# Expert weight loading on the sync queue: one backing tensor, batched early loads, and paced late and overflow loads

A Trainium2 kernel in raw Bass, reviewed for correctness before it was run.

## The reference

~~~python
import numpy as np
import jax
import jax.numpy as jnp
def _softmax(x, axis=-1):
    return jax.nn.softmax(x, axis=axis)
def _gelu(x):
    return jax.nn.gelu(x, approximate=True)
def _silu(x):
    return jax.nn.silu(x)
def _sigmoid(x):
    return jax.nn.sigmoid(x)
def _layernorm(x, axis=-1, eps=1e-05):
    m = jnp.mean(x, axis=axis, keepdims=True)
    v = jnp.var(x, axis=axis, keepdims=True)
    return (x - m) / jnp.sqrt(v + eps)
def _scatter_add(tgt, idx, src, axis=0):
    return tgt.at[idx].add(src)
def _segment_sum(src, seg, n):
    return jax.ops.segment_sum(src, seg, n)
kernel_name = 'mk_prb_d1_jaxref_r8_c2dca7'
def setup_inputs(seed: int=0):
    np.random.seed(seed)
    _w = jnp.asarray
    def _L0_attn_setup():
        import math
        import jax, jax.numpy as jnp
        import numpy as np
        B, S, D, H = (1, 256, 256, 16)
        HD = D // H
        SCALE = HD ** (-0.5)
        EPS = 1e-05
        def _layernorm(y, w, b):
            mu = jnp.mean(y, -1, keepdims=True)
            var = jnp.mean((y - mu) ** 2, -1, keepdims=True)
            return (y - mu) * jax.lax.rsqrt(var + EPS) * w + b
        key = jax.random.key(seed)
        ks = jax.random.split(key, 8)
        std = D ** (-0.5)
        return {'x': jax.random.normal(ks[0], (B, S, D), jnp.float32), 'wq': jax.random.normal(ks[1], (D, D), jnp.float32) * std, 'wk': jax.random.normal(ks[2], (D, D), jnp.float32) * std, 'wv': jax.random.normal(ks[3], (D, D), jnp.float32) * std, 'wg': jax.random.normal(ks[4], (D, D), jnp.float32) * std, 'wo': jax.random.normal(ks[5], (D, D), jnp.float32) * std, 'ln_w': jnp.ones((D,), jnp.float32), 'ln_b': jnp.zeros((D,), jnp.float32)}
    _L0_attn_in = _L0_attn_setup()
    def _L0_ffn_setup():
        import jax, jax.numpy as jnp
        import numpy as np
        B, S, H = (1, 64, 256)
        I = 192
        E = 32
        K = 4
        SCALE = 1.8
        key = jax.random.key(seed)
        ks = jax.random.split(key, 9)
        init = lambda k, shape: jax.random.normal(k, shape, jnp.float32) * (1.0 / np.sqrt(shape[-1]))
        return {'x': jax.random.normal(ks[0], (B, S, H), jnp.float32), 'router_w': init(ks[1], (E, H)), 'router_b': jnp.zeros((E,), jnp.float32), 'gate_w': init(ks[2], (E, I, H)), 'up_w': init(ks[3], (E, I, H)), 'down_w': init(ks[4], (E, H, I)), 'shared_gate_w': init(ks[5], (I, H)), 'shared_up_w': init(ks[6], (I, H)), 'shared_down_w': init(ks[7], (H, I))}
    _L0_ffn_in = _L0_ffn_setup()
    _d = {'L0_attn_x': _L0_attn_in['x'], 'L0_attn_wq': _L0_attn_in['wq'], 'L0_attn_wk': _L0_attn_in['wk'], 'L0_attn_wv': _L0_attn_in['wv'], 'L0_attn_wg': _L0_attn_in['wg'], 'L0_attn_wo': _L0_attn_in['wo'], 'L0_attn_ln_w': _L0_attn_in['ln_w'], 'L0_attn_ln_b': _L0_attn_in['ln_b'], 'L0_ffn_router_w': _L0_ffn_in['router_w'], 'L0_ffn_router_b': _L0_ffn_in['router_b'], 'L0_ffn_gate_w': _L0_ffn_in['gate_w'], 'L0_ffn_up_w': _L0_ffn_in['up_w'], 'L0_ffn_down_w': _L0_ffn_in['down_w'], 'L0_ffn_shared_gate_w': _L0_ffn_in['shared_gate_w'], 'L0_ffn_shared_up_w': _L0_ffn_in['shared_up_w'], 'L0_ffn_shared_down_w': _L0_ffn_in['shared_down_w']}
    _x0 = _d['L0_attn_x']
    _d['L0_attn_x'] = jax.random.normal(jax.random.fold_in(jax.random.key(seed), 1), (2, 512, 256), dtype=_x0.dtype)
    del _x0
    return _d
def reference(L0_attn_x, L0_attn_wq, L0_attn_wk, L0_attn_wv, L0_attn_wg, L0_attn_wo, L0_attn_ln_w, L0_attn_ln_b, L0_ffn_router_w, L0_ffn_router_b, L0_ffn_gate_w, L0_ffn_up_w, L0_ffn_down_w, L0_ffn_shared_gate_w, L0_ffn_shared_up_w, L0_ffn_shared_down_w):
    def _L0_attn_ref(x, wq, wk, wv, wg, wo, ln_w, ln_b):
        import math
        import jax, jax.numpy as jnp
        import numpy as np
        B, S, D, H = (1, 256, 256, 16)
        HD = D // H
        SCALE = HD ** (-0.5)
        EPS = 1e-05
        def _layernorm(y, w, b):
            mu = jnp.mean(y, -1, keepdims=True)
            var = jnp.mean((y - mu) ** 2, -1, keepdims=True)
            return (y - mu) * jax.lax.rsqrt(var + EPS) * w + b
        bsz, seq_len, dim = x.shape
        def proj(w):
            return (x @ w.T).reshape(bsz, seq_len, H, HD).transpose(0, 2, 1, 3)
        q, k, v = (proj(wq), proj(wk), proj(wv))
        attn = jnp.einsum('bhid,bhjd->bhij', q, k) * SCALE
        gammas = 1.0 - jnp.exp(jnp.linspace(math.log(1 / 32), math.log(1 / 64), H)).astype(x.dtype)
        dist = jnp.arange(seq_len)[:, None] - jnp.arange(seq_len)[None, :]
        decay = gammas[:, None, None] ** jnp.abs(dist)[None]
        causal = (dist >= 0).astype(x.dtype)[None]
        scores = attn * (decay * causal)[None]
        y = jnp.einsum('bhij,bhjd->bhid', scores, v)
        y = y.transpose(0, 2, 1, 3).reshape(bsz, seq_len, dim)
        y = _layernorm(y, ln_w, ln_b)
        g = jax.nn.silu(x @ wg.T)
        return y * g @ wo.T
    def _L0_ffn_ref(x, router_w, router_b, gate_w, up_w, down_w, shared_gate_w, shared_up_w, shared_down_w):
        import jax, jax.numpy as jnp
        import numpy as np
        B, S, H = (1, 64, 256)
        I = 192
        E = 32
        K = 4
        SCALE = 1.8
        b, s, h = x.shape
        xf = x.reshape(-1, h).astype(jnp.float32)
        logits = xf @ router_w.T + router_b
        top_vals, top_idx = jax.lax.top_k(logits, K)
        rw = jax.nn.softmax(top_vals, axis=-1) * SCALE
        combine = jnp.einsum('tke,tk->te', jax.nn.one_hot(top_idx, E, dtype=xf.dtype), rw)
        g = jax.nn.silu(jnp.einsum('th,eih->tei', xf, gate_w))
        u = jnp.einsum('th,eih->tei', xf, up_w)
        routed = jnp.einsum('tei,ehi,te->th', g * u, down_w, combine)
        sg = jax.nn.silu(xf @ shared_gate_w.T)
        su = xf @ shared_up_w.T
        shared = sg * su @ shared_down_w.T
        return (routed + shared).reshape(b, s, h)
    x = L0_attn_x
    xn = _layernorm(x, axis=-1)
    x = x + _L0_attn_ref(xn, L0_attn_wq, L0_attn_wk, L0_attn_wv, L0_attn_wg, L0_attn_wo, L0_attn_ln_w, L0_attn_ln_b) + _L0_ffn_ref(xn, L0_ffn_router_w, L0_ffn_router_b, L0_ffn_gate_w, L0_ffn_up_w, L0_ffn_down_w, L0_ffn_shared_gate_w, L0_ffn_shared_up_w, L0_ffn_shared_down_w)
    return x
_drawn_inputs = setup_inputs
def setup_inputs(seed=0):
    import zlib
    import numpy as np
    out = dict(_drawn_inputs(seed))
    spreads = {'L0_attn_ln_w': (1.0, 0.2), 'L0_attn_ln_b': (0.0, 0.1), 'L0_ffn_router_b': (0.0, 0.1)}
    factors = {}
    for name, (base, spread) in spreads.items():
        noise = np.random.default_rng([zlib.crc32(name.encode()), seed]).standard_normal(out[name].shape)
        drawn = base * np.exp(spread * noise) if base else spread * noise
        out[name] = jnp.asarray(drawn.astype(out[name].dtype))
    for name, factor in factors.items():
        out[name] = (out[name] * factor).astype(out[name].dtype)
    return out
~~~

## The kernel before

This version passed the check below.

Parts that the change does not touch are left out, as marked.

~~~python
from contextlib import ExitStack
import numpy as np
import concourse.bass as bass
from concourse import mybir
F32 = mybir.dt.float32
BF16 = mybir.dt.bfloat16
U32 = mybir.dt.uint32
I32 = mybir.dt.int32
ALU = mybir.AluOpType
ACT = mybir.ActivationFunctionType
AX_X = mybir.AxisListType.X
P = 128
BATCH, SEQ, D = 2, 512, 256
TOK = BATCH * SEQ
NT = TOK // P
CPB = SEQ // P
KT = D // P
H, HD = 16, 16
HG = P // HD
SCALE = HD ** -0.5
EPS = 1e-5
E, TOPK, I = 32, 4, 192
I2 = I - P
RSCALE = 1.8
RSQRT_MAGIC = 0x5F3759DF
ROWS = TOK * TOPK
NA = NT * TOPK
MB = 3 * P
EW = KT * MB + D
PAIRS = E // 2
PW = 2 * EW + D
EARLY = 9
SUB = 32
SUBS = P // SUB
OW = KT * 2 * I + 2 * D
STATIC_O = 4
MAX_O = (TOPK * (TOK - P) // SUB) // SUBS
NB = E + MAX_O
O_BASE = (5, 8, 11, 14)
O_HOME = (0, 3 * PW, 6 * PW, 0)
O_FREES = (2, 5, 8, None)
O_LATER = 3 * PW
RING = 8
AHEAD = 4
YRING = 4
T_RANK, T_INVERT, T_EXPERT = 1, 4, 5
DVE_PARTS, POOL_TILES = (((1, 0, D), (2, 0, D)), ((4, 0, D), (5, 0, D)), ((7, 0, D // 2), (7, D // 2, D))), (0, 3, 6)
TOTAL_ORDER = (1, 2, 0, 4, 5, 3, 6, 7)
WARM_UP = 16
CT = 32
C_ID = 0
C_BM = C_ID + P
C_QD = C_BM + P
C_KD = C_QD + KT * P
C_GC = C_KD + H
C_PM = C_GC + KT
C_IO = C_PM + 2
C_PI = C_IO + P
C_FILL = C_PI + 1
C_TK = C_FILL + 1
C_LT = C_TK + NA
C_EB = C_LT + P
C_ED = C_EB + E
C_END = C_ED + E
def head_of_slot(s):
    r, g, par = s // 4, s // 2 % 2, s % 2
    return HG * g + 2 * r + par
def constants():
    gammas = (1.0 - np.exp(np.linspace(np.log(1 / 32), np.log(1 / 64), H)).astype(np.float32)).astype(np.float64)
    i = np.arange(P)
    c = np.zeros((P, C_END))
    c[:, C_ID:C_ID + P] = np.eye(P)
    c[:, C_BM:C_BM + P] = i[:, None] // HD == i[None, :] // HD
    for g in range(KT):
        row_gamma = gammas[HG * g + i // HD]
        c[:, C_QD + g * P:C_QD + (g + 1) * P] = SCALE * row_gamma[:, None] ** (i[None, :] + 1)
        c[:, C_GC + g] = row_gamma ** P
    c[:, C_KD:C_KD + H] = gammas[None, :] ** (P - 1 - i[:, None])
    for par in range(2):
        c[:, C_PM + par] = i // HD % 2 == par
    c[:, C_IO:C_IO + P] = i[None, :]
    c[:, C_PI] = i
    c[:, C_FILL] = ROWS + P + i
    for t in range(NT):
        for k in range(TOPK):
            c[:, C_TK + t * TOPK + k] = 1 + k * NT + t
    c[:, C_LT:C_LT + P] = i[:, None] < i[None, :]
    e = np.arange(E)
    c[:, C_EB:C_EB + E] = P * e[None, :]
    c[:, C_ED:C_ED + E] = E * P - P - P * e[None, :]
    dist = i[None, :] - i[:, None]
    decay = np.zeros((P, H, P))
    for s in range(H):
        decay[:, s] = np.where(dist >= 0, SCALE * gammas[head_of_slot(s)] ** np.maximum(dist, 0), 0.0)
    return c.astype(np.float32), decay.reshape(P, H * P).astype(np.float32)
def token_blocks():
    seq = [("P", 0), ("P", 1)]
    for p in range(PAIRS):
        if p + 1 < PAIRS:
            seq += [("P", 2 * p + 2), ("P", 2 * p + 3)]
        if p in O_BASE:
            seq.append(("O", O_BASE.index(p)))
    return seq
SEQ_X = token_blocks()
AT = {b: k for k, b in enumerate(SEQ_X)}
COLUMN = [n if kind == "P" else E + n for kind, n in SEQ_X]
X_ORDER = [b for b in SEQ_X if b[0] == "O" or b[1] % 2 == 0]
X_AT = {b: k for k, b in enumerate(X_ORDER)}
def build(nc, x, consts, decay, w_router, w_qkvg, w_out, w_sgu, w_sd1, w_sd2, lnwb, rbias, w_exp, w_ovf, w_ovf2, xn_rows, y_rows, out):
    with ExitStack() as ctx:
        def sb(name, shape, dt=F32):
            return ctx.enter_context(nc.sbuf_tensor(name, shape, dt))
        def sem(name):
            return ctx.enter_context(nc.semaphore(name))
        w_early = sb("w_early", [P, EARLY * PW])
        arena = sb("arena", [P, 21650])
        used = [0]
        def early(*shape, dt=F32):
            n = int(np.prod(shape)) * mybir.dt.size(dt) // 4
            ap = arena[:, used[0]:used[0] + n]
            used[0] += n
            assert used[0] <= arena.shape[1]
            if dt != F32:
                ap = ap.bitcast(dt)
            if len(shape) == 2:
                ap = ap.rearrange("p (a b) -> p a b", a=shape[0])
            return ap
        def pair_weights(p):
            return w_early[:, p * PW:(p + 1) * PW] if p < EARLY else arena[:, (p - EARLY) * PW:(p - EARLY + 1) * PW]
        x_sb = sb("x_sb", [P, NT, D])
        cst = sb("cst", [P, C_END])
        rw = sb("rw", [P, NA])
        codes = sb("codes", [P, NB, 2], U32)
        eid_row = sb("eid_row", [1, P + 1], I32)
        vz = early(2, H * CT)
        xnT = early(KT, TOK)
        dec = early(H * P)
        wqkvg = early(KT, 4 * D)
        st = early(H * P)
        xn = st.rearrange("p (t d) -> p t d", t=NT)
        wo = early(KT, D)
        wsgu = early(KT, 2 * I)
        wsd1 = early(D)
        lnw = early(D)
        lnb = early(D)
        wr = early(KT, E)
        rb = early(E)
        qk = early(2, 4 * P)
        qeo = early(2, 2 * KT * P)
        qd = early(2, KT * P)
        v = early(2, D)
        wsd2 = early(D)
        stats = early(NT, 6)
        mv = early(NT, 2)
        rstd = early(NT)
        var = early(NT)
        newton = early(NT)
        half_v = early(NT)
        gate = early(3, D)
        ktok = early(D)
        state = early(KT * P)
        pmask = early(KT * P)
        ystats = early(6)
        ymv = early(2)
        yrstd = early(1)
        yn = early(2, D)
        z1 = early(D)
        z = early(2, D)
        sgs = early(I)
        hs = early(2, I)
        yT = early(KT * P)
        zT = early(KT * P)
        hT1 = early(P)
        hT2 = early(P)
        logits = early(NT, E)
        top = early(NT, 8)
        topi = early(NT, 8, dt=U32)
        topf = early(NT, TOPK)
        ex = early(NT, TOPK)
        exs = early(NT)
# ... lines 181 to 203 left out
        eid = early(1)
        xg_mem = sb("xg_mem", [P, RING * D])
        xg = xg_mem[:, :].rearrange("p (a b) -> p a b", a=RING)
        pos_hot = xg_mem[:, :].bitcast(BF16).rearrange("p (a b) -> p a b", a=NA)
        xb_mem = sb("xb_mem", [P, 5 * KT * P])
        xbT = xb_mem[:, 0:4 * KT * P].rearrange("p (a b) -> p a b", a=2)
        xbO = xb_mem[:, 4 * KT * P:5 * KT * P]
        blk_hot = xb_mem[:, 0:NA * NB // 2].bitcast(BF16).rearrange("p (a b) -> p a b", a=NA)
        y_mem = sb("y_mem", [P, YRING * D])
        ysb = y_mem[:, :].rearrange("p (a b) -> p a b", a=YRING)
        prod = y_mem[:, 0:NA * E].rearrange("p (a b) -> p a b", a=NA)
        h_mem = sb("h_mem", [P, 12 * P + 2 * I + 2 * P])
        blk_code = h_mem[:, 0:NA * NB].bitcast(BF16).rearrange("p (a b) -> p a b", a=NA)
        silA = h_mem[:, 0:2 * P].rearrange("p (a b) -> p a b", a=2)
# ... lines 218 to 222 left out
        hTO = h_mem[:, 10 * P:12 * P]
        gidx = sb("gidx", [P, 1], U32)
        sidx = sb("sidx", [P, 1], U32)
        back = w_early[:, 0:NA * D].rearrange("p (t k d) -> p t k d", t=NT, k=TOPK)
        bank = [ctx.enter_context(nc.psum_tensor(f"bank{i}", [P, 512], F32)) for i in range(8)]
        ps_tr, ps_qk, ps_vg, ps_sg, ps_s0, ps_s1, ps_y, ps_po = bank
# ... lines 229 to 266 left out
        trb_ps = sem("trb_ps")
        trb_sb = sem("trb_sb")
        o_ps = sem("o_ps")
        res_sb = sem("res_sb")
        out_done = sem("out_done")
        xn_out = sem("xn_out")
        we_in = [sem(f"we_in{p}") for p in range(PAIRS)]
        wo_in = [sem(f"wo_in{j}") for j in range(STATIC_O)]
        ones_sb = sem("ones_sb")
        pool_cst = sem("pool_cst")
        soft_in = sem("soft_in")
        soft_ex = sem("soft_ex")
        mask_sb = sem("mask_sb")
        rank_ps = sem("rank_ps")
        rank_sb = sem("rank_sb")
        hot_sb = sem("hot_sb")
        inv_ps = sem("inv_ps")
        inv_sb = sem("inv_sb")
        eid_ps = sem("eid_ps")
        eid_in = sem("eid_in")
        eid_sb = sem("eid_sb")
        codes_in = sem("codes_in")
        pool_go = sem("pool_go")
        tok_in = [sem(f"tok_in{i}") for i in range(RING)]
        xt_ps = sem("xt_ps")
        xt_sb = sem("xt_sb")
        gu_ps = sem("gu_ps")
        sil_sb = sem("sil_sb")
        h_sb = sem("h_sb")
        dn_ps = sem("dn_ps")
        ys_sb = sem("ys_sb")
        sent = [sem(f"sent{i}") for i in range(YRING)]
        og_ps = sem("og_ps")
        osil_sb = sem("osil_sb")
        oh_sb = sem("oh_sb")
        oht_ps = sem("oht_ps")
        oht_sb = sem("oht_sb")
        od_ps = sem("od_ps")
        l_idx = sem("l_idx")
        l_tok = sem("l_tok")
        l_w = sem("l_w")
        l_xt = sem("l_xt")
        l_xb = sem("l_xb")
        l_og = sem("l_og")
        l_sil = sem("l_sil")
        l_h = sem("l_h")
        l_ht = sem("l_ht")
        l_hb = sem("l_hb")
        l_od = sem("l_od")
        l_y = sem("l_y")
        l_sent = sem("l_sent")
        l_end = sem("l_end")
        l_turn = sem("l_turn")
        back_in = [sem(f"back_in{i}") for i in range(NT)]
        wtd_sb = sem("wtd_sb")
        tot_sb = [sem(f"tot_sb{i}") for i in range(NT)]
        block = ctx.enter_context(nc.Block())
        x_v = x.rearrange("b (t p) d -> p (b t) d", p=P)
        out_v = out.rearrange("b (t p) d -> p (b t) d", p=P)
        def states_before(t):
            return sum(1 for u in range(t) if u % CPB < CPB - 1)
        def need(eng, semaphore, value):
            if not isinstance(value, int) or value > 0:
                eng.wait_ge(semaphore, value)
        def later_rounds(eng, body):
            eng.wait_ge(eid_sb, 1)
            rounds = eng.value_load(eid_row[0:1, P:P + 1], min_val=0, max_val=MAX_O - STATIC_O)
            with eng.If(rounds > 0):
                with eng.Fori(0, MAX_O - STATIC_O) as q:
                    with eng.If(q < rounds):
                        body(q)
        def x_done(k):
            kind, n = SEQ_X[k]
            return X_AT[kind, n - n % 2 if kind == "P" else n] + 1
        @block.sync
        def _(sp):
            for u in range(NT // 2):
                s = slice(2 * u, 2 * u + 2)
                sp.dma_start(x_sb[:, s, :], x_v[:, s, :]).then_inc(x_in[u], 16)
            sp.dma_start(wqkvg[:, :, 0:2 * D], w_qkvg[:, :, 0:2 * D]).then_inc(wqk_in, 16)
            sp.dma_start(wqkvg[:, :, 2 * D:4 * D], w_qkvg[:, :, 2 * D:4 * D]).then_inc(wvg_in, 16)
            sp.dma_start(wsgu[:, :, :], w_sgu).then_inc(wsg_in, 16)
            sp.dma_start(dec[:, :], decay).then_inc(d_in, 16)
            sp.dma_start(wo[:, :, :], w_out).then_inc(w_in, 16)
            sp.dma_start(wsd1[:, :], w_sd1).then_inc(w_in, 16)
            sp.dma_start(wsd2[0:I2, :], w_sd2).then_inc(w_in, 16)
            sp.dma_start(lnw[:, :], lnwb[0].partition_broadcast(P)).then_inc(w_in, 16)
            sp.dma_start(lnb[:, :], lnwb[1].partition_broadcast(P)).then_inc(w_in, 16)
            for half in range(2):
                s = slice(half * NT // 2, (half + 1) * NT // 2)
                sp.wait_ge(xn_done, (half + 1) * NT // 2)
                sp.dma_start(xn_rows.rearrange("(t p) d -> p t d", p=P)[:, s, :], xn[:, s, :]).then_inc(xn_out, 16)
            def pair_in(p):
                sp.dma_start(pair_weights(p), w_exp[:, p * PW:(p + 1) * PW]).then_inc(we_in[p], 16)
            def overflow_in(first, home, signal):
                for j in range(SUBS):
                    e = sp.value_load(eid_row[0:1, bass.ds(first + j, 1)], min_val=0, max_val=E - 1)
                    o = home + j * OW
                    sp.dma_start(w_early[:, o:o + OW - D], w_ovf[bass.ds(e * P, P), :]).then_inc(signal, 16)
                    sp.dma_start(w_early[0:I2, o + OW - D:o + OW], w_ovf2[bass.ds(e * I2, I2), :]).then_inc(signal, 16)
            def static_overflow(j):
                if O_FREES[j] is None:
                    sp.wait_ge(od_ps, 1)
                else:
                    sp.wait_ge(dn_ps, 2 * (O_FREES[j] + 1))
                overflow_in(SUBS * j, O_HOME[j], wo_in[j])
            for p in range(EARLY):
                pair_in(p)
            sp.wait_ge(xn_out, 32)
            sp.wait_ge(res_sb, NT)
            sp.wait_ge(eid_sb, 1)
            for p in range(EARLY, 12):
                pair_in(p)
            static_overflow(0)
            pair_in(12)
            pair_in(13)
            static_overflow(1)
            pair_in(14)
            pair_in(15)
            static_overflow(2)
            static_overflow(3)
            def later(q):
                sp.wait_ge(l_idx, q + 1)
                overflow_in(SUBS * STATIC_O + SUBS * q, O_LATER, l_w)
            later_rounds(sp, later)
            for w in range(YRING):
                sp.wait_ge(sent[w], 16 * sum(k % YRING == w for k in range(len(SEQ_X))))
            sp.wait_ge(l_end, 1)
            y_v = y_rows.rearrange("(k t p) d -> t p k d", t=NT, p=P)
            for t in range(NT):
                sp.dma_start(back[:, t], y_v[t]).then_inc(back_in[t], 16)
            for t in TOTAL_ORDER:
                sp.wait_ge(tot_sb[t], sum(n == t for pair in DVE_PARTS for n, _, _ in pair) + (t in POOL_TILES))
                sp.dma_start(out_v[:, t, :], x_sb[:, t, :]).then_inc(out_done, 16)
            sp.wait_ge(out_done, 16 * NT)
        @block.scalar
        def _(act):
            act.dma_start(cst[:, :], consts).then_inc(c_in, 16)
            act.wait_ge(ones_sb, 1)
            nc.scalar.activation(sgs[:, 0:1], ones_bf[:, 0:1], ACT.Silu)
            act.dma_start(wr[:, :, :], w_router).then_inc(r_in, 16)
            act.dma_start(rb[:, :], rbias.partition_broadcast(P)).then_inc(r_in, 16)
            def take_features(u):
                act.wait_ge(xnT_ps, u + 1)
                nc.scalar.copy(xnT[:, :, 2 * u * P:2 * (u + 1) * P],
                               ps_s[u % 2][:, :].rearrange("p (g n) -> p g n", g=KT)).then_inc(xnT_sb, 1)
            def take_projections(t):
                act.wait_ge(qk_ps, t + 1)
                nc.scalar.copy(qk[:, t % 2, :], ps_qk[:, :]).then_inc(qk_sb, 1)
                act.wait_ge(vg_ps, t + 1)
                nc.scalar.copy(v[:, t % 2, :], ps_vg[:, 0:D]).then_inc(vg_sb, 1)
                nc.scalar.activation(gate[:, t % 3, :], ps_vg[:, D:2 * D], ACT.Silu).then_inc(vg_sb, 1)
            def take_shared_gate(t):
                act.wait_ge(sg_ps, t + 1)
                nc.scalar.activation(sgs[:, :], ps_sg[:, 0:I], ACT.Silu).then_inc(sgs_sb, 1)
            def take_transposed(t):
                act.wait_ge(trb_ps, t + 1)
                nc.scalar.copy(hT1[:, :], ps_tr[:, 0:P]).then_inc(trb_sb, 1)
                nc.scalar.copy(hT2[0:I2, :], ps_tr[0:I2, P:2 * P]).then_inc(trb_sb, 1)
                nc.scalar.copy(zT[:, :], ps_tr[:, 2 * P:4 * P]).then_inc(trb_sb, 1)
            def take_outputs(t):
                act.wait_ge(y_ps, t + 1)
                nc.scalar.copy(yT[:, :], ps_y[:, 0:D]).then_inc(yt_sb, 1)
            def take_pair_tokens(p):
                act.wait_ge(xt_ps, X_AT["P", 2 * p] + 1)
                need(act, gu_ps, 2 * (p - 1))
                nc.scalar.copy(xbT[:, p % 2, :], ps_xt[p % 2][:, :]).then_inc(xt_sb, 1)
            def take_overflow_tokens(j):
                act.wait_ge(xt_ps, X_AT["O", j] + 1)
                nc.scalar.copy(xbO, ps_ot[:, 0:KT * P]).then_inc(xt_sb, 1)
            def gate_unit(n):
                act.wait_ge(gu_ps, n + 1)
                gu, c = ps_gu[n % 2], slice(2 * P, 3 * P)
                nc.scalar.activation(silA[:, n % 2, :], gu[:, 0:P], ACT.Silu).then_inc(sil_sb, 1)
                if n % 2 == 0:
                    nc.scalar.activation(silC[0:I2, 0, :], gu[I2:P, c], ACT.Silu).then_inc(sil_sb, 1)
                else:
                    nc.scalar.activation(silC[I2:P, 1, :], gu[0:I2, c], ACT.Silu).then_inc(sil_sb, 1)
            def gate_overflow():
                return nc.scalar.activation(silO, ps_og[:, 0:I], ACT.Silu)
            def take_overflow_hidden():
                return nc.scalar.copy(hTO, ps_ot[:, KT * P:2 * KT * P])
            def expert_step(s):
                if s + 1 < PAIRS:
                    take_pair_tokens(s + 1)
# ... lines 452 to 502 left out
        def _(pool):
# ... lines 504 to 588 left out
            for i, n in enumerate(POOL_TILES):
                for k in range(TOPK):
                    pool.wait_ge(wtd_sb, TOPK * i + k + 1)
                    ins = nc.gpsimd.tensor_tensor(x_sb[:, n, :], x_sb[:, n, :], back[:, n, k, :], ALU.add)
                    if k < TOPK - 1:
                        step(ins)
                    else:
                        ins.then_inc(tot_sb[n], 1)
        @block.vector
        def _(dve):
# ... lines 599 to 603 left out
            def inverse_sqrt(y, variance, v, a, h, between=()):
# ... lines 605 to 614 left out
                for _ in range(3):
                    if y.shape[-1] == 1:
                        link(nc.vector.scalar_tensor_tensor(a, y, y, h, ALU.mult, ALU.mult))
                    else:
                        link(nc.vector.tensor_tensor(a, y, y, ALU.mult))
                        link(nc.vector.tensor_tensor(a, a, h, ALU.mult))
# ... lines 621 to 623 left out
            def moments(t):
                if t % 2 == 0:
                    dve.wait_ge(x_in[t // 2], 16)
                return nc.vector.bn_stats(stats[:, t, :], x_sb[:, t, :])
            def aggregate(t):
                return nc.vector.bn_aggr(mv[:, t, :], stats[:, t, :])
            def normalise(t):
                nc.vector.tensor_scalar(xn[:, t, :], x_sb[:, t, :], mv[:, t, 0:1], rstd[:, t:t + 1],
# ... lines 632 to 724 left out
            def make_codes():
# ... lines 726 to 731 left out
                nc.vector.tensor_scalar(codes[:, 0:NB, 0], codes[:, 0:NB, 1], TOK - 1, None,
                                        ALU.bitwise_and).then_inc(codes_in, 1)
                step(nc.vector.tensor_scalar(rounds_i[0:1, :], ends[0:1, E - 1:E], float(STATIC_O * SUBS - SUBS + 1),
                                             float(-(STATIC_O * SUBS - SUBS + 1)), ALU.max, ALU.add))
                nc.vector.tensor_scalar(eid_row[:, P:P + 1], rounds_i[0:1, :], SUBS.bit_length() - 1, None,
                                        ALU.logical_shift_right)
                step(nc.vector.tensor_scalar(le[:, :], ends[:, :], cst[:, C_PI:C_PI + 1], None, ALU.is_le))
# ... lines 739 to 743 left out
            def decay_scores(t, r):
                dve.wait_ge(sc_ps, 4 * t + r + 1)
                if t == 0 and r == 0:
                    dve.wait_ge(d_in, 16)
                    dve.wait_ge(xn_out, 32)
# ... lines 749 to 757 left out
            def update_state(t):
                dve.wait_ge(pr_ps, states_before(t) + 1)
                first = t % CPB == 0
                to = state if first else pmask
                ins = nc.vector.tensor_tensor(to[:, :].rearrange("p (g n) -> p g n", g=KT),
                                              ps_po[:, 0:KT * P].rearrange("p (g n) -> p g n", g=KT),
                                              cst[:, C_BM:C_BM + P].unsqueeze(1).broadcast_to([P, KT, P]), ALU.mult)
                if first:
                    ins.then_inc(st_sb, 1)
                    return
                step(ins)
                for g in range(KT):
# ... lines 770 to 788 left out
            def multiply_unit(n):
# ... lines 790 to 792 left out
                nc.vector.tensor_tensor(hA[:, n % 4, :], silA[:, n % 2, :], gu[:, P:2 * P], ALU.mult).then_inc(h_sb, 1)
                half = slice(0, I2) if n % 2 == 0 else slice(I2, P)
                nc.vector.tensor_tensor(hC[half, p % 2, :], silC[half, n % 2, :], gu[half, c], ALU.mult).then_inc(h_sb, 1)
            def take_result(k, ps):
# ... lines 797 to 799 left out
            def multiply_overflow():
                return nc.vector.tensor_tensor(hO, silO, ps_og[:, I:2 * I], ALU.mult)
            def results(s):
                for j in range(2):
# ... lines 804 to 822 left out
            for t in range(NT):
# ... lines 824 to 849 left out
                if t + 1 < NT:
                    shared_hidden(t + 1)
                else:
                    multiply_unit(0)
                if t == T_RANK:
# ... lines 855 to 860 left out
            for s in range(PAIRS + 1):
                expert_step(s, (lambda: add_residual(NT - 1)) if s == 2 else None)
            def later(q):
                for w in range(YRING):
# ... lines 865 to 875 left out
            for pair in DVE_PARTS:
                done = {}
                for k in range(TOPK):
                    for n, lo, hi in pair:
                        if k == 0:
                            dve.wait_ge(back_in[n], 16)
                        else:
                            dve.wait_ge(dve_step, done[n, lo])
                        a = n * TOPK + k
                        ins = nc.vector.scalar_tensor_tensor(x_sb[:, n, lo:hi], back[:, n, k, lo:hi], rw[:, a:a + 1],
                                                             x_sb[:, n, lo:hi], ALU.mult, ALU.add)
                        if k < TOPK - 1:
                            steps[0] += 1
                            done[n, lo] = steps[0]
                            ins.then_inc(dve_step, 1)
                        else:
                            ins.then_inc(tot_sb[n], 1)
        @block.tensor
        def _(pe):
# ... lines 895 to 939 left out
            def tokens(g, t):
                return xnT[:, g, t * P:(t + 1) * P]
            def project_qk(t, between=lambda m: None):
                if t >= 1:
# ... lines 944 to 993 left out
            def from_state(t):
# ... lines 995 to 1000 left out
                if t % CPB == 0:
                    return
                pe.wait_ge(st_sb, states_before(t))
                for g in range(KT):
# ... lines 1005 to 1018 left out
                if t % CPB == 0:
                    last.then_inc(pr_ps, 1)
            def weigh_values(t):
                pe.wait_ge(sc_sb, 4 * t + 4)
                pe.wait_ge(vz_sb, 2 * (t + 1))
                for g in range(KT):
                    for par in range(2):
                        for r in range(HG // 2):
                            s = 4 * r + 2 * g + par
                            h = head_of_slot(s)
                            last = nc.tensor.matmul(ps_y[CT * r:CT * (r + 1), g * P:(g + 1) * P],
                                                    vz[:, t % 2, h * CT:(h + 1) * CT], st[:, s * P:(s + 1) * P],
                                                    start=(g == 0 and par == 0 and t % CPB == 0),
                                                    stop=(par == 1), skip_group_check=True)
                last.then_inc(y_ps, 1)
            def transpose_outputs(t):
                pe.wait_ge(yt_sb, t + 1)
                for g in range(KT):
                    last = nc.tensor.transpose(ps_y[:, D + g * P:D + (g + 1) * P], yT[:, g * P:(g + 1) * P], ident)
                last.then_inc(yt_ps, 1)
            def transpose_back(t):
                pe.wait_ge(hs_sb, t + 1)
                pe.wait_ge(z_sb, t + 1)
                nc.tensor.transpose(ps_tr[:, 0:P], hs[:, t % 2, 0:P], ident)
                nc.tensor.transpose(ps_tr[0:I2, P:2 * P], hs[:, t % 2, P:I], ident)
                for g in range(KT):
                    last = nc.tensor.transpose(ps_tr[:, (2 + g) * P:(3 + g) * P], z[:, t % 2, g * P:(g + 1) * P], ident)
                last.then_inc(trb_ps, 1)
            def project_out(t):
                pe.wait_ge(trb_sb, 3 * t + 1)
                if t == 0:
                    pe.wait_ge(w_in, 80)
                pe.wait_ge(st_sb, states_before(min(t + 2, NT)))
                if t >= 1:
                    pe.wait_ge(res_sb, t)
                o = ps_po[:, D:2 * D]
                nc.tensor.matmul(o, hT1[:, :], wsd1[:, :], start=True, stop=False)
                pe.wait_ge(trb_sb, 3 * t + 2)
                nc.tensor.matmul(o, hT2[0:I2, :], wsd2[0:I2, :], start=False, stop=False)
                pe.wait_ge(trb_sb, 3 * t + 3)
                for g in range(KT):
                    last = nc.tensor.matmul(o, zT[:, g * P:(g + 1) * P], wo[:, g, :], start=False, stop=(g == KT - 1))
                last.then_inc(o_ps, 1)
            def transpose_pair(p):
                for j in range(2):
                    k = AT["P", 2 * p + j]
                    pe.wait_ge(tok_in[k % RING], 16 * (k // RING + 1))
                if p >= 2:
                    pe.wait_ge(xt_sb, X_AT["P", 2 * (p - 2)] + 1)
                for j in range(2):
                    k = AT["P", 2 * p + j]
                    for g in range(KT):
                        last = nc.tensor.transpose(ps_xt[p % 2][:, (2 * g + j) * P:(2 * g + j + 1) * P],
                                                   xg[:, k % RING, g * P:(g + 1) * P], ident)
                last.then_inc(xt_ps, 1)
            def transpose_overflow(w):
                for g in range(KT):
                    last = nc.tensor.transpose(ps_ot[:, g * P:(g + 1) * P], xg[:, w, g * P:(g + 1) * P], ident)
                return last
            def gate_up(n):
                p, j = n // 2, n % 2
                pe.wait_ge(xt_sb, X_AT["P", 2 * p] + 1)
                need(pe, h_sb, 2 * (n - 1))
                if j == 0:
                    pe.wait_ge(we_in[p], 16)
                w = pair_weights(p)
                for m in range(3):
                    for g in range(KT):
                        o = j * EW + g * MB + m * P
                        last = nc.tensor.matmul(ps_gu[j][:, m * P:(m + 1) * P], w[:, o:o + P],
                                                xbT[:, p % 2, (2 * g + j) * P:(2 * g + j + 1) * P],
                                                start=(g == 0), stop=(g == KT - 1))
                last.then_inc(gu_ps, 1)
            def down(p):
                pe.wait_ge(h_sb, 4 * p + 4)
                if p >= 1:
                    pe.wait_ge(ys_sb, AT["P", 2 * p - 1] + 1)
                w = pair_weights(p)
                for j in range(2):
                    nc.tensor.matmul(ps_dn[j][:, 0:D], hA[:, 2 * (p % 2) + j, :], w[:, j * EW + KT * MB:(j + 1) * EW],
                                     start=True, stop=False)
                for j in range(2):
                    rows = slice(j * I2, (j + 1) * I2)
                    nc.tensor.matmul(ps_dn[j][:, 0:D], hC[rows, p % 2, :], w[rows, 2 * EW:2 * EW + D],
                                     start=False, stop=True).then_inc(dn_ps, 1)
            def overflow_gate_up(home):
                for g in range(KT):
                    for j in range(SUBS):
                        rows = slice(SUB * j, SUB * (j + 1))
                        o = home + j * OW + g * 2 * I
                        last = nc.tensor.matmul(ps_og[rows, 0:2 * I], xbO[:, g * P + SUB * j:g * P + SUB * (j + 1)],
                                                w_early[:, o:o + 2 * I], start=(g == 0), stop=(g == KT - 1),
                                                skip_group_check=True)
                return last
            def transpose_overflow_hidden():
                for g, f in enumerate((0, I2)):
                    last = nc.tensor.transpose(ps_ot[:, (KT + g) * P:(KT + g + 1) * P], hO[:, f:f + P], ident)
                return last
            def overflow_down(home):
                for j in range(SUBS):
                    rows = slice(SUB * j, SUB * (j + 1))
                    o = home + j * OW + KT * 2 * I
                    nc.tensor.matmul(ps_og[rows, 0:D], hTO[:, P + SUB * j:P + SUB * (j + 1)],
                                     w_early[:, o:o + D], start=True, stop=False, skip_group_check=True)
                for j in range(SUBS):
                    rows = slice(SUB * j, SUB * (j + 1))
                    o = home + j * OW + KT * 2 * I + D
                    last = nc.tensor.matmul(ps_og[rows, 0:D], hTO[0:I2, SUB * j:SUB * (j + 1)],
                                            w_early[0:I2, o:o + D], start=False, stop=True, skip_group_check=True)
                return last
            def expert_step(s):
                if s + 1 < PAIRS:
                    transpose_pair(s + 1)
                if s in O_BASE:
                    j = O_BASE.index(s)
                    k = AT["O", j]
                    pe.wait_ge(tok_in[k % RING], 16 * (k // RING + 1))
                    pe.wait_ge(res_sb, NT)
                    transpose_overflow(k % RING).then_inc(xt_ps, 1)
                if 0 < s < PAIRS:
                    gate_up(2 * s)
                if s == 2:
                    project_out(NT - 1)
                if s - 2 in O_BASE:
                    j = O_BASE.index(s - 2)
                    pe.wait_ge(oh_sb, j + 1)
                    transpose_overflow_hidden().then_inc(oht_ps, 1)
                if s < PAIRS:
                    gate_up(2 * s + 1)
                if s - 1 in O_BASE:
# ... lines 1149 to 1151 left out
                    if j >= 1:
                        pe.wait_ge(ys_sb, AT["O", j - 1] + 1)
                    pe.wait_ge(wo_in[j], 16 * 2 * SUBS)
                    overflow_gate_up(O_HOME[j]).then_inc(og_ps, 1)
                if s >= 1:
# ... lines 1157 to 1180 left out
            for t in range(NT):
# ... lines 1182 to 1189 left out
                elif more:
                    project_qk(t + 1)
                else:
                    transpose_pair(0)
                scores(t, 1)
                if t >= 1 and more:
                    project_vg(t + 1)
                route(t)
# ... lines 1198 to 1204 left out
                if more:
                    project_shared(t + 1)
                else:
                    pe.wait_ge(hs_sb, NT)
                    gate_up(0)
# ... lines 1210 to 1216 left out
            def later(q):
                pe.wait_ge(l_tok, 16 * (q + 1))
                transpose_overflow(0).then_inc(l_xt, 1)
                pe.wait_ge(l_xb, q + 1)
                pe.wait_ge(l_w, 16 * 2 * SUBS * (q + 1))
                overflow_gate_up(O_LATER).then_inc(l_og, 1)
                pe.wait_ge(l_h, q + 1)
# ... lines 1224 to 1227 left out
def expert_weights(a):
    gate, up, down = (a["ffn_" + n + "_w"] for n in ("gate", "up", "down"))
    def feature_major(w, e, g):
        return w[e, :, g * P:(g + 1) * P].T
    pairs = []
    for p in range(PAIRS):
        for j in range(2):
            e = 2 * p + j
            for g in range(KT):
                wg, wu = feature_major(gate, e, g), feature_major(up, e, g)
                pairs += [wg[:, :P], wu[:, :P]] + ([wu[:, P:], wg[:, P:]] if j == 0 else [wg[:, P:], wu[:, P:]])
            pairs.append(down[e, :, :P].T)
        pairs.append(np.concatenate([down[2 * p, :, P:].T, down[2 * p + 1, :, P:].T], axis=0))
    w_exp = np.ascontiguousarray(np.concatenate(pairs, axis=1))
    w_ovf = np.concatenate([gate.transpose(0, 2, 1)[:, :P], up.transpose(0, 2, 1)[:, :P],
                            gate.transpose(0, 2, 1)[:, P:], up.transpose(0, 2, 1)[:, P:],
                            down.transpose(0, 2, 1)[:, I2:]], axis=2)
    w_ovf = np.ascontiguousarray(w_ovf).reshape(E * P, OW - D)
    w_ovf2 = np.ascontiguousarray(down.transpose(0, 2, 1)[:, :I2]).reshape(E * I2, D)
    return w_exp, w_ovf, w_ovf2
def kernel(**inp):
    import concourse.bacc as bacc
    from concourse.bass_utils import run_bass_kernel_spmd
    a = {k[3:]: np.asarray(v) for k, v in inp.items()}
    def by_rows(w):
        return np.ascontiguousarray(w.reshape(-1, P, w.shape[1]).transpose(1, 0, 2))
    consts, decay = constants()
    w_exp, w_ovf, w_ovf2 = expert_weights(a)
    arrays = {
        "x": a["attn_x"],
# ... lines 1258 to 1266 left out
        "rbias": a["ffn_router_b"],
        "w_exp": w_exp,
        "w_ovf": w_ovf,
        "w_ovf2": w_ovf2,
    }
    nc = bacc.Bacc("TRN2", target_bir_lowering=False, num_devices=1)
    args = [nc.dram_tensor(n + "_dram", v.shape, F32, kind="ExternalInput").ap() for n, v in arrays.items()]
    out = nc.dram_tensor("out_dram", (BATCH, SEQ, D), F32, kind="ExternalOutput").ap()
    xn_rows = nc.dram_tensor("xn_rows", (TOK, D), F32, kind="Internal").ap()
    y_rows = nc.dram_tensor("y_rows", (ROWS, D), F32, kind="Internal").ap()
    build(nc, *args, xn_rows, y_rows, out)
    r = run_bass_kernel_spmd(nc, [{n + "_dram": v for n, v in arrays.items()}], core_ids=[0])
    return r.results[0]["out_dram"]
~~~

## The change

The change puts `w_early` and `arena` into one tensor `w_mem`, so that pair `p` always sits at column `p * PW` and several pairs can arrive in one DMA. The nine early pairs come in three batches of `BATCH_IN = 3`, and the tensor engine waits on the semaphore of the last pair of each batch through `landed_with`. Late pairs and overflow weights are paced on the sync queue, so that only a few large transfers are outstanding at once and the token gathers and result stores get their share of the DMA engines.

~~~diff
--- before.py
+++ after.py
@@ -39,8 +39,9 @@
 O_BASE = (5, 8, 11, 14)
 O_HOME = (0, 3 * PW, 6 * PW, 0)
 O_FREES = (2, 5, 8, None)
 O_LATER = 3 * PW
+BATCH_IN = 3
 RING = 8
 AHEAD = 4
 YRING = 4
 T_RANK, T_INVERT, T_EXPERT = 1, 4, 5
@@ -111,10 +112,11 @@
         def sb(name, shape, dt=F32):
             return ctx.enter_context(nc.sbuf_tensor(name, shape, dt))
         def sem(name):
             return ctx.enter_context(nc.semaphore(name))
-        w_early = sb("w_early", [P, EARLY * PW])
-        arena = sb("arena", [P, 21650])
+        w_mem = sb("w_mem", [P, EARLY * PW + 21650])
+        w_early = w_mem[:, 0:EARLY * PW]
+        arena = w_mem[:, EARLY * PW:EARLY * PW + 21650]
         used = [0]
         def early(*shape, dt=F32):
             n = int(np.prod(shape)) * mybir.dt.size(dt) // 4
             ap = arena[:, used[0]:used[0] + n]
@@ -327,8 +329,10 @@
             return sum(1 for u in range(t) if u % CPB < CPB - 1)
         def need(eng, semaphore, value):
             if not isinstance(value, int) or value > 0:
                 eng.wait_ge(semaphore, value)
+        def landed_with(p):
+            return p // BATCH_IN * BATCH_IN + BATCH_IN - 1 if p < EARLY else p
         def later_rounds(eng, body):
             eng.wait_ge(eid_sb, 1)
             rounds = eng.value_load(eid_row[0:1, P:P + 1], min_val=0, max_val=MAX_O - STATIC_O)
             with eng.If(rounds > 0):
@@ -355,12 +359,14 @@
             for half in range(2):
                 s = slice(half * NT // 2, (half + 1) * NT // 2)
                 sp.wait_ge(xn_done, (half + 1) * NT // 2)
                 sp.dma_start(xn_rows.rearrange("(t p) d -> p t d", p=P)[:, s, :], xn[:, s, :]).then_inc(xn_out, 16)
-            def pair_in(p):
-                sp.dma_start(pair_weights(p), w_exp[:, p * PW:(p + 1) * PW]).then_inc(we_in[p], 16)
+            def pairs_in(p, n):
+                sp.dma_start(w_mem[:, p * PW:(p + n) * PW], w_exp[:, p * PW:(p + n) * PW]).then_inc(we_in[p + n - 1], 16)
             def overflow_in(first, home, signal):
                 for j in range(SUBS):
+                    if j >= 2 and signal is not l_w:
+                        sp.wait_ge(signal, 16 * (2 * j - 2))
                     e = sp.value_load(eid_row[0:1, bass.ds(first + j, 1)], min_val=0, max_val=E - 1)
                     o = home + j * OW
                     sp.dma_start(w_early[:, o:o + OW - D], w_ovf[bass.ds(e * P, P), :]).then_inc(signal, 16)
                     sp.dma_start(w_early[0:I2, o + OW - D:o + OW], w_ovf2[bass.ds(e * I2, I2), :]).then_inc(signal, 16)
@@ -369,22 +375,30 @@
                     sp.wait_ge(od_ps, 1)
                 else:
                     sp.wait_ge(dn_ps, 2 * (O_FREES[j] + 1))
                 overflow_in(SUBS * j, O_HOME[j], wo_in[j])
-            for p in range(EARLY):
-                pair_in(p)
+            def late_pair(p):
+                sp.wait_ge(we_in[p - 1], 16)
+                pairs_in(p, 1)
+            for p in range(0, EARLY, BATCH_IN):
+                pairs_in(p, BATCH_IN)
             sp.wait_ge(xn_out, 32)
             sp.wait_ge(res_sb, NT)
             sp.wait_ge(eid_sb, 1)
             for p in range(EARLY, 12):
-                pair_in(p)
+                late_pair(p)
+            sp.wait_ge(we_in[11], 16)
             static_overflow(0)
-            pair_in(12)
-            pair_in(13)
+            sp.wait_ge(wo_in[0], 16 * 2 * SUBS)
+            late_pair(12)
+            late_pair(13)
+            sp.wait_ge(we_in[13], 16)
             static_overflow(1)
-            pair_in(14)
-            pair_in(15)
+            sp.wait_ge(wo_in[1], 16 * 2 * SUBS)
+            late_pair(14)
+            late_pair(15)
             static_overflow(2)
+            sp.wait_ge(wo_in[2], 16 * 2 * SUBS)
             static_overflow(3)
             def later(q):
                 sp.wait_ge(l_idx, q + 1)
                 overflow_in(SUBS * STATIC_O + SUBS * q, O_LATER, l_w)
@@ -1079,9 +1093,9 @@
                 p, j = n // 2, n % 2
                 pe.wait_ge(xt_sb, X_AT["P", 2 * p] + 1)
                 need(pe, h_sb, 2 * (n - 1))
                 if j == 0:
-                    pe.wait_ge(we_in[p], 16)
+                    pe.wait_ge(we_in[landed_with(p)], 16)
                 w = pair_weights(p)
                 for m in range(3):
                     for g in range(KT):
                         o = j * EW + g * MB + m * P
~~~

## The check

The check is the build for the chip, then a run in the instruction-level simulator with its race detector on. The run must end, and the outputs must be finite and agree with the reference within bounds. The ways it can end:

A. it passes
B. a data race: two accesses to the same memory (SBUF, PSUM or DRAM) that nothing orders, a PSUM bank conflict among them
C. a semaphore race: a wait that different increments can meet, or an increment or clear that is not ordered with a wait and can change what the wait sees
D. deadlock or hang: instructions wait on each other for ever, whether the build finds the cycle, the simulator stops, or the run times out
E. NaN or inf turns up in an output or on the way
F. wrong values: finite, but they differ from the reference by more than the check allows
G. a read of memory that was never written or still holds another tile's data, or an access out of bounds
H. the build refuses the kernel: no space, an operand or instruction that the hardware rules do not allow, or a check of the builder such as low-precision accumulation
I. the chip stops the program with an error

## The review, before the run

**Pacing inside `overflow_in` (least trusted).** For each static overflow block, eight DMAs add 16 each to one semaphore `wo_in[j]`, two per sub-block. The new line is `if j >= 2 and signal is not l_w: sp.wait_ge(signal, 16 * (2 * j - 2))`.
- At j = 2, four DMAs have been issued (possible total 64) and the wait asks for 32.
- At j = 3, at most six have been issued (possible total 96) and the wait asks for 64.

Nothing orders the completions of these four or six transfers. The two kinds also differ in shape: 128 rows of `OW - D` columns against `I2` = 64 rows of `D` columns. The small transfer of sub-block 1 may finish before the large one of sub-block 0.

So 32 can come from any two of four DMAs, or from partial counts of all four. The Trainium skill ("DMA: Bandwidth & Descriptors") says completion is not FIFO per issuing engine. It also says that two DMAs in flight on one semaphore can fill each other's count.

No data hangs on this wait, since PE still waits for the full `16 * 2 * SUBS` = 128. The values would therefore be right, but the wait itself is ambiguous.

The visible DMA waits elsewhere avoid this. They ask for the whole issued sum (`w_in` 80, `xn_out` 32, `out_done` 16·NT) or use a semaphore per transfer or slot (`x_in[u]`, `we_in[p]`, `back_in[t]`, `tok_in[k % RING]`). The only escape is a detector that treats DMAs of one queue as completing in order.

**Early batches.** `pairs_in(0,3)`, `(3,3)` and `(6,3)` increment `we_in[2]`, `we_in[5]` and `we_in[8]`, once each. `landed_with` maps pairs 0–2, 3–5 and 6–8 to 2, 5 and 8, and maps p ≥ 9 to itself. `late_pair(9)` waits on `we_in[8]`, which batch three does increment. No visible wait names an index that is never incremented.

**Addresses.** EW = 1024 and PW = 2304. Pair p ≥ 9 was at `arena[(p - 9) * PW]`, and `arena` starts at `EARLY * PW`, so `w_mem[:, p * PW:]` is the same place. Sixteen pairs end at 36864, below 42386. The batch copy from `w_exp` uses the same columns on both sides.

**Space and types.** 42386 fp32 is 169,544 bytes per partition, the same sum as the two former tensors. `early` still slices, bitcasts and rearranges an AP, and `arena.shape[1]` is still 21650. Free-dimension steps do not grow; only the partition row does.

**Reuse of weight memory.** An overflow block takes 4 · 1280 = 5120 columns, within three pairs (6912). Block 0 waits for `dn_ps` 6, block 1 for 12 and block 2 for 18. PE reaches those counts only after waiting on batches 0, 1 and 2, so DMA write, PE read and DMA overwrite are chained. Block 3 waits on `od_ps`, after PE has consumed block 0. Late pairs still follow `xn_out`, `res_sb` and `eid_sb`.

**Deadlock.** The new sync waits name only DMAs already issued on that queue (`we_in[8..14]`, `wo_in[0..3]`), and those transfers wait for nothing afterwards. PE needs `wo_in[0]` at step 6, while block 0 needs only pair 2's down projection, at step 3. The later blocks have similar slack.

**Other new full waits.** `sp.wait_ge(wo_in[0], 16 * 2 * SUBS)` and its fellows ask for the total, so only one set of increments meets them. Excluding `l_w` is right, because its count accumulates over `q` and a constant would go stale.

**Numerics and uninitialised reads.** No arithmetic changes, and PE still waits for the complete weights before it reads them.

Chances: A 0.22, B 0.03, C 0.68, D 0.02, E 0.005, F 0.01, G 0.01, H 0.02, I 0.005.

Forecast: C

## The result

The version failed with a semaphore race.

~~~text
SemaphoreRace: SP (I-131) waits for semaphore $160 wo_in0 >= 32, which can be met by SP (I-98) (incremented it to 16), SP (I-105) (incremented it to 32) and also by SP (I-121) (incremented it to 48), SP (I-128) (incremented it to 64): on hardware the wait may pass after either.
~~~

## The repair

A later version passed the same check. Against the failing version:

~~~diff
--- before.py
+++ after.py
@@ -358,20 +358,20 @@
             sp.dma_start(lnb[:, :], lnwb[1].partition_broadcast(P)).then_inc(w_in, 16)
             for half in range(2):
                 s = slice(half * NT // 2, (half + 1) * NT // 2)
                 sp.wait_ge(xn_done, (half + 1) * NT // 2)
                 sp.dma_start(xn_rows.rearrange("(t p) d -> p t d", p=P)[:, s, :], xn[:, s, :]).then_inc(xn_out, 16)
             def pairs_in(p, n):
                 sp.dma_start(w_mem[:, p * PW:(p + n) * PW], w_exp[:, p * PW:(p + n) * PW]).then_inc(we_in[p + n - 1], 16)
             def overflow_in(first, home, signal):
                 for j in range(SUBS):
-                    if j >= 2 and signal is not l_w:
-                        sp.wait_ge(signal, 16 * (2 * j - 2))
+                    if j >= 1 and signal is not l_w:
+                        sp.wait_ge(signal, 32 * j)
                     e = sp.value_load(eid_row[0:1, bass.ds(first + j, 1)], min_val=0, max_val=E - 1)
                     o = home + j * OW
                     sp.dma_start(w_early[:, o:o + OW - D], w_ovf[bass.ds(e * P, P), :]).then_inc(signal, 16)
                     sp.dma_start(w_early[0:I2, o + OW - D:o + OW], w_ovf2[bass.ds(e * I2, I2), :]).then_inc(signal, 16)
             def static_overflow(j):
                 if O_FREES[j] is None:
                     sp.wait_ge(od_ps, 1)
                 else:
                     sp.wait_ge(dn_ps, 2 * (O_FREES[j] + 1))
~~~

## Why

**The fault.** `overflow_in` issues two DMAs per trip of `j`, and both end in `.then_inc(signal, 16)`. For a static block all eight increments go to one semaphore, `wo_in[j]` of that block. The added lines pace the loop:

`if j >= 2 and signal is not l_w:`
`sp.wait_ge(signal, 16 * (2 * j - 2))`

The counts for block 0 are:
- Trip j = 0 issues two DMAs, bringing the possible total to 32.
- Trip j = 1 issues two more without a wait, bringing it to 64.
- Trip j = 2 waits for 16 · 2 = 32 while four DMAs may be in flight.
- Trip j = 3 would wait for 64 with six issued, a possible total of 96.

The message matches the third entry. I-98 and I-105 are the two DMAs of j = 0 (16 and 32), and I-121 and I-128 are those of j = 1 (48 and 64). I-131 is the wait of j = 2, the first in this block that asks for `wo_in0 >= 32`.

The wait reads as "the first sub-block has landed", but the semaphore counts arrivals without naming them. Nothing orders the four completions. The transfers also differ in size: 128 rows of `OW - D` = 1024 fp32 values (512 KiB) against 64 rows of 256 (64 KiB). The threshold can therefore be met by increments of j = 1 while a transfer of j = 0 is still moving.

The message names only this wait. By the same arithmetic the wait of j = 3 is ambiguous too, and so are both waits in the other static blocks, which run the same lines.

**The repair.** Two lines change: the condition becomes `j >= 1` and the threshold becomes `32 * j`. The two changes together give these counts:
- At j = 1, two DMAs have been issued, total 32, and the wait asks for 32.
- At j = 2, four, total 64, and the wait asks for 64.
- At j = 3, six, total 96, and the wait asks for 96.

Each wait now equals everything issued so far on that semaphore, so only one set of increments can meet it. This cures the ambiguity and does not merely hide it. The price is tighter pacing: within a static block at most one sub-block's pair of DMAs is outstanding, where two pairs were meant to overlap. What that costs in time is not shown.

**What has nothing to do with it.** These parts of the change are untouched by the repair and are in the version that passed:
- the joined tensor `w_mem`
- `pairs_in` with `BATCH_IN`
- `landed_with`
- `late_pair`
- the full waits such as `sp.wait_ge(wo_in[0], 16 * 2 * SUBS)`

The last of these asks for 128, the whole sum of a block. The exclusion `signal is not l_w` also stays.

**Other cures.** Dropping the inner wait, as in the version before the change, would also remove the ambiguous threshold (not run with the rest of the change). Two sub-blocks could be kept in flight with a semaphore per in-flight slot, each awaited for its full count, by PE as well (not run).

## On a chip

The early wake-up can really happen on a chip: the Trainium skill page "DMA: Bandwidth & Descriptors" says that DMAs complete in no fixed order per issuing engine, and that two in flight on one semaphore can fill each other's count. In the code shown it would loosen the pacing but not spoil values, because the sub-blocks go to disjoint columns and PE still waits for `wo_in[j], 16 * 2 * SUBS` before it reads. No run on a chip is shown.

## The review in hindsight

The review named both the line and the letter. The deciding step was to set the threshold against the amount already issued: "At j = 2, four DMAs have been issued (possible total 64) and the wait asks for 32." It then asked whether anything orders those four completions, and found nothing.

It also kept two questions apart: whether data could be read too early (no, since PE waits for 128) and whether the wait has one meaning (no). The harmlessness of the first did not lead it to clear the second. Comparing with other DMA waits in the printed code, such as `w_in` 80 (the whole issued sum) and `we_in[p]` (a semaphore per transfer), showed that this wait departed from them.

## What to carry to other kernels

When a change adds pacing to a DMA loop, write down for each trip the total that any engine may have issued on the semaphore by the time the wait can pass, and the threshold of the wait. If several DMAs share the semaphore and the threshold is below that total, the wait does not by itself say which of them has landed. Check whether the wait asks for the whole issued sum, or whether each in-flight slot has its own semaphore that is awaited for its full count. Do this even where the wait guards no data, since the race detector judges the wait itself.
